# Multi-layer graph network with message passing over block-sorted edges

A Trainium2 kernel in raw Bass, and a series of changes to it. Each change is traced through the code, then its result is given.

The kernel first sorts 200,000 edges by target block and scatters one 53-word record per edge to DRAM: SP loads the edge attributes into two staging halves, the scalar and vector engines pack them into `rec`, and gpsimd scatters `rec` through the indices in `slot_ring`. Each edge pass then runs 408 groups of four 128-edge tiles: SP loads records or indices, gpsimd gathers node rows, PE multiplies the messages with one-hot matrices, and the vector engine adds the sums from `ps_sum` into `accT`. Node products and transposes between the passes work on seven batches of seven blocks, with PE, scalar and vector handing PSUM buffers to each other. Ordering comes from counting semaphores wrapped in `Signal`, with two-, three- and six-deep rings whose thresholds are computed from the group or trip index.

## The inputs

The reference program's inputs, by name, type and shape:

~~~text
x: float32 [6250, 96]
src: int32 [200000]
dst: int32 [200000]
edge_attr_17: float32 [200000, 17]
edge_attr_32: float32 [200000, 32]
L0_gnn_W: float32 [96, 96]
L0_gnn_b: float32 [96]
L1_gnn_mW1: float32 [128, 96]
L1_gnn_mb1: float32 [96]
L1_gnn_mW2: float32 [96, 96]
L1_gnn_mb2: float32 [96]
L1_gnn_gW1: float32 [128, 96]
L1_gnn_gb1: float32 [96]
L1_gnn_gW2: float32 [96, 1]
L1_gnn_gb2: float32 [1]
L1_gnn_uW1: float32 [192, 96]
L1_gnn_ub1: float32 [96]
L1_gnn_uW2: float32 [96, 96]
L1_gnn_ub2: float32 [96]
L1_gnn_ln_g: float32 [96]
L1_gnn_ln_b: float32 [96]
L2_gnn_W1: float32 [96, 17]
L2_gnn_b1: float32 [96]
L2_gnn_W2: float32 [96, 96]
L2_gnn_b2: float32 [96]
L2_gnn_Ws: float32 [96, 96]
L2_gnn_bs: float32 [96]
L2_gnn_Wn: float32 [96, 96]
L2_gnn_bn: float32 [96]
L3_gnn_W_in: float32 [96, 96]
L3_gnn_b_in: float32 [96]
L3_gnn_gcn_W: float32 [3, 96, 96]
L3_gnn_gcn_b: float32 [3, 96]
L3_gnn_W_out: float32 [96, 96]
L3_gnn_b_out: float32 [96]
~~~

## The kernel

This version passes the check below. Parts that the changes do not touch are left out, as marked.

~~~python
import numpy as np
import concourse.bass as bass
from concourse import mybir
from contextlib import ExitStack
F32 = mybir.dt.float32
I32 = mybir.dt.int32
ALU = mybir.AluOpType
ACT = mybir.ActivationFunctionType
AX = mybir.AxisListType
SP, PE, DVE, POOL, ACTE = (mybir.EngineType.SP, mybir.EngineType.PE, mybir.EngineType.DVE,
                           mybir.EngineType.Pool, mybir.EngineType.Activation)
P = 128
N, D, E = 6250, 96, 200000
EA, EB = 32, 17
NB = -(-N // P)
NP = NB * P
FULL = N // P
REST = N - FULL * P
SC = 16
COLS = -(-(-(-E // P)) // SC) * SC
LAST = E - (P - 1) * COLS
assert 0 < LAST <= COLS and LAST % SC == 0
G = 4
GPI = 6
TILES = (COLS * P + NB * (P - 1)) // P
TURNS = -(-TILES // (G * GPI))
Q = TURNS * GPI
T = Q * G
SLOTS = T * P
R_A, R_ONE_A, R_B, R_ONE_B = 0, EA, EA + 1, EA + 1 + EB
R_SRC, R_LANE = R_ONE_B + 1, R_ONE_B + 2
RW = R_LANE + 1
KA, KB = EA + 1, EB + 1
GB = 7
GS = NB // GB
EPS = 1e-5
class Signal:
    def __init__(self, ctx, nc, name):
        self.sem = ctx.enter_context(nc.semaphore(name))
        self.n = 0
def chain(eng, sig, ins):
    ins.then_inc(sig.sem, 1)
    sig.n += 1
    eng.wait_ge(sig.sem, sig.n)
def turns(eng, stages):
    def turn(i):
        for s in range(GPI):
# ... lines 48 to 55 left out
    turn(TURNS)
def wait_past(eng, sem, base, q):
    if isinstance(q, int) and q <= 0:
        return
    eng.wait_ge(sem, base + q)
def graph_kernel(nc, x_in, src_in, dst_in, e17, e32, w):
    out_h = w["out"]
    top = ExitStack()
    with top:
        def sem(name):
            return Signal(top, nc, name)
        def sbuf(name, shape, dt=F32, ctx=top):
            return ctx.enter_context(nc.sbuf_tensor(name, shape, dt))
        rec_h = nc.dram_tensor("edge_records", (SLOTS, RW), F32, kind="Internal").ap()
        tab_h = nc.dram_tensor("node_rows", (NP, D), F32, kind="Internal").ap()
        tab2_h = nc.dram_tensor("node_rows_wide", (NP, 2 * D), F32, kind="Internal").ap()
# ... lines 72 to 156 left out
        def dyn(start, n):
            return bass.ds(start, n)
        sort_ctx = ExitStack()
        with sort_ctx:
            def tmp(name, shape, dt=F32):
                return sbuf(name, shape, dt, sort_ctx)
# ... lines 163 to 184 left out
            FK = 12
# ... lines 186 to 190 left out
            PC = T // 4
            assert T % 4 == 0 and PC <= 512 and T % FK == 0
            with nc.psum_tensor("ps_sort", [P, 6, 512], F32) as ps, nc.Block("sort") as block:
                @block.sync
                def _(sp):
                    sp.wait_ge(vec.sem, 2)
                    for t, a in ((dst_i, dst_in), (src_i, src_in)):
                        lanes = a[0:(P - 1) * COLS].rearrange("(p j) -> p j", j=COLS)
                        last = a[(P - 1) * COLS:E].rearrange("(p j) -> p j", p=1)
                        sp.dma_start(t[0:96, :], lanes[0:96, :]).then_inc(loaded.sem, 16)
                        sp.dma_start(t[96:P - 1, :], lanes[96:P - 1, :]).then_inc(loaded.sem, 16)
                        sp.dma_start(t[P - 1:P, 0:LAST], last).then_inc(loaded.sem, 16)
                    sp.wait_ge(pattern.sem, 1)
                    sp.dma_start(
                        rec_h.rearrange("(p a k) w -> p a (k w)", p=P, k=FK),
                        unused[:, :, :].rearrange("p k w -> p (k w)").unsqueeze(1)
                        .to_broadcast([P, T // FK, FK * RW])).then_inc(filled.sem, 16)
                    sp.wait_ge(filled.sem, 16)
# ... lines 209 to 241 left out
                def _(g):
                    g.iota(iota[:, :], [[1, P]], base=0, channel_multiplier=0,
                           allow_small_or_imprecise_dtypes=True).then_inc(made.sem, 1)
                    g.iota(tile_no[:, :], [[1, T]], base=0, channel_multiplier=0,
                           allow_small_or_imprecise_dtypes=True).then_inc(made.sem, 1)
                    g.memset(ident[:, :], 0.0).then_inc(made.sem, 1)
                    g.memset(ones_p[:, :], 1.0).then_inc(made.sem, 1)
                    g.memset(before[:, :], 1.0).then_inc(made.sem, 1)
                    g.wait_ge(made.sem, 5)
                    g.affine_select(out=ident[:, :], in_=ident[:, :], compare_op=ALU.not_equal, fill=1.0,
                                    base=0, pattern=[[-1, P]], channel_multiplier=1).then_inc(made.sem, 1)
                    g.affine_select(out=before[:, :], in_=before[:, :], compare_op=ALU.is_gt, fill=0.0,
                                    base=0, pattern=[[1, P]], channel_multiplier=-1).then_inc(made.sem, 1)
                    g.memset(block_w[:, :], float(P)).then_inc(made.sem, 1)
                MADE = 8
                @block.vector
                def _(v):
# ... lines 259 to 276 left out
                    with v.Fori(0, NB) as b:
                        v.tensor_scalar(mask[:, :], blk_f[:, :], iota[:, dyn(b, 1)], None, ALU.is_equal,
                                        ALU.add, accum_out=count[:, dyn(b, 1)]).then_inc(vec.sem, 1)
                        v.wait_ge(vec.sem, n0 + b + 1)
                    vec.n = n0 + NB
# ... lines 282 to 303 left out
                    with v.Fori(0, NB) as b:
# ... lines 305 to 307 left out
                        v.tensor_tensor_scan(rank[:, :], ones_c[:, :], mask[:, :], offs[:, dyn(b, 1)],
                                             ALU.mult, ALU.add).then_inc(vec.sem, 1)
                        v.wait_ge(vec.sem, n0 + b * 3 + 2)
                        v.sem_inc(passed_v.sem, 1)
                        v.copy_predicated(pos[:, :], mask[:, :].bitcast(I32), rank[:, :]).then_inc(vec.sem, 1)
                        v.wait_ge(vec.sem, n0 + b * 3 + 3)
                    vec.n = n0 + 3 * NB
                    v.wait_ge(vec.sem, vec.n)
                    chain(v, vec, v.tensor_scalar(pos[:, :], pos[:, :], -1.0, None, ALU.add))
                    chain(v, vec, v.tensor_copy(blk_i[:, :], pos[:, :]))
                    lane4, tile4 = mask[:, :].bitcast(I32), rank[:, :].bitcast(I32)
                    chain(v, vec, v.tensor_scalar(slot_i[:, :], blk_i[:, :], -(G * P), None, ALU.bitwise_and))
                    chain(v, vec, v.tensor_scalar(lane4, blk_i[:, :], P - 1, 2, ALU.bitwise_and,
                                                  ALU.logical_shift_left))
# ... lines 322 to 326 left out
                def _(pe):
                    pe.wait_ge(made.sem, MADE)
                    pe.wait_ge(counted.sem, 1)
                    pe.matmul(ps[:, 0, 0:NB], before[:, :], count[:, :], start=True, stop=True)
                    pe.matmul(ps[:, 1, 0:NB], ones_p[:, :], count[:, :], start=True,
                              stop=True).then_inc(offsets.sem, 1)
                    pe.wait_ge(steps_up.sem, 1)
                    for c in range(4):
                        last = pe.matmul(ps[0:1, 2 + c, 0:PC], block_w[:, :], tile_no[:, c * PC:(c + 1) * PC],
                                         start=True, stop=True)
                    last.then_inc(columns.sem, 1)
            HC = SC // 2
            with nc.Block("scatter") as block:
                a_rows = e32[0:(P - 1) * COLS, :].rearrange("(p j) c -> p j c", j=COLS)
                b_rows = e17[0:(P - 1) * COLS, :].rearrange("(p j) c -> p j c", j=COLS)
                LT = LAST // SC
                ST = COLS // SC
                def both(eng, body):
                    for k in range(2):
                        body(0, k)
                    with eng.Fori(1, ST) as i:
                        for k in range(2):
                            body(i, k)
                @block.sync
                def _(sp):
                    def load(i, k, last):
                        col = i * SC + k * HC
                        sp.wait_ge(packed_a.sem, i * 2 + k + 1)
                        sp.wait_ge(packed_b.sem, i * 2 + k + 1)
                        for st, rows, flat in ((st_a, a_rows, e32), (st_b, b_rows, e17)):
                            sp.dma_start(st[0:96, k], rows[0:96, dyn(col, HC), :]).then_inc(stage_in[k].sem, 16)
                            sp.dma_start(st[96:P - 1, k],
                                         rows[96:P - 1, dyn(col, HC), :]).then_inc(stage_in[k].sem, 16)
                            if last:
                                sp.dma_start(st[P - 1:P, k].rearrange("p j c -> p (j c)"),
                                             flat[dyn(col + (P - 1) * COLS, HC), :]
                                             .rearrange("(o j) c -> o (j c)", o=1)).then_inc(stage_in[k].sem, 16)
                            else:
                                sp.sem_inc(stage_in[k].sem, 16)
                    with sp.Fori(0, LT) as i:
                        load(i, 0, True)
                        load(i, 1, True)
                    with sp.Fori(LT, ST) as i:
                        load(i, 0, False)
                        load(i, 1, False)
                @block.scalar
                def _(a):
                    a.sem_inc(packed_a.sem, 2)
                    def body(i, k):
                        a.wait_ge(stage_in[k].sem, (i + 1) * 96)
                        wait_past(a, scattered[k].sem, 0, i * (16 * HC))
                        a.activation(rec[:, k, :, R_A:R_A + EA], st_a[:, k], ACT.Copy).then_inc(packed_a.sem, 1)
                    both(a, body)
                @block.vector
                def _(v):
                    v.sem_inc(packed_b.sem, 2)
                    n0 = vec.n
                    def body(i, k):
                        cols = dyn(i * SC + k * HC, HC)
                        v.wait_ge(stage_in[k].sem, (i + 1) * 96)
                        wait_past(v, scattered[k].sem, 0, i * (16 * HC))
                        v.tensor_copy(rec[:, k, :, R_B:R_B + EB], st_b[:, k])
                        v.tensor_copy(rec[:, k, :, R_SRC].bitcast(I32), src_i[:, cols])
                        v.tensor_copy(rec[:, k, :, R_LANE], lane_f[:, cols])
                        v.tensor_copy(slot_ring[:, k, :], slot_i[:, cols]).then_inc(packed_b.sem, 1)
                    both(v, body)
                @block.gpsimd
                def _(g):
                    def body(i, k):
                        g.wait_ge(packed_a.sem, i * 2 + k + 3)
                        g.wait_ge(packed_b.sem, i * 2 + k + 3)
                        g.sem_inc(scatter_go.sem, 1)
                        for j in range(HC):
                            g.indirect_dma_start(
                                out=rec_h, out_offset=bass.IndirectOffsetOnAxis(ap=slot_ring[:, k, j:j + 1], axis=0),
                                in_=rec[:, k, j, :], in_offset=None).then_inc(scattered[k].sem, 16)
                    both(g, body)
                    for k in range(2):
                        g.wait_ge(scattered[k].sem, ST * 16 * HC)
        hT = sbuf("hT", [D + 1, NP])
        wide = sbuf("wide", [P, GB, 2 * D])
# ... lines 408 to 410 left out
        uT = sbuf("uT", [D + 1, GB * P])
        with nc.Block("ones") as block:
            @block.gpsimd
            def _(g):
                g.memset(hT[D:D + 1, :], 1.0).then_inc(made.sem, 1)
                g.memset(uT[D:D + 1, :], 1.0).then_inc(made.sem, 1)
            @block.vector
            def _(v):
                v.tensor_tensor(wsT[D:D + 1, :], wsT[D:D + 1, :], bn_row[D:D + 1, :], ALU.add).then_inc(vec.sem, 1)
                vec.n += 1
                v.tensor_scalar(half_gb2[:, :], gb2[:, :], 0.5, None, ALU.mult).then_inc(vec.sem, 1)
                vec.n += 1
                v.wait_ge(vec.sem, vec.n)
        def rows_bc(t):
            return t[:, :].unsqueeze(2).to_broadcast([P, NB, D])
        def norm_steps(block, src, dst, sq, finish, n_done=1):
            @block.vector
            def _(v):
                chain(v, vec, v.reduce_sum(s_sum[:, :], src[:, :, :], AX.X))
                chain(v, vec, v.tensor_scalar(s_sum[:, :], s_sum[:, :], 1.0 / D, None, ALU.mult))
                chain(v, centred, v.tensor_tensor(dst[:, :, :], src[:, :, :], rows_bc(s_sum), ALU.subtract))
                v.wait_ge(squared.sem, centred.n)
                chain(v, vec, v.reduce_sum(s_var[:, :], sq[:, :, :], AX.X))
                chain(v, variance, v.tensor_scalar(s_var[:, :], s_var[:, :], 1.0 / D, EPS, ALU.mult, ALU.add))
                v.wait_ge(deviated.sem, centred.n)
                chain(v, vec, v.reciprocal(s_rstd[:, :], s_std[:, :]))
                finish(v)
            @block.scalar
            def _(a):
                k = squared.n + 1
                a.wait_ge(centred.sem, k)
                a.activation(sq[:, :, :], dst[:, :, :], ACT.Square).then_inc(squared.sem, 1)
                a.wait_ge(variance.sem, k)
                a.activation(s_std[:, :], s_var[:, :], ACT.Sqrt).then_inc(deviated.sem, 1)
                squared.n = deviated.n = k
        def norm_relu(table):
            with nc.Block() as block, nc.sbuf_tensor(nc_name("sq"), [P, NB, D], F32) as sq:
# ... lines 448 to 452 left out
                def _(g):
                    g.memset(accT[:, :], 0.0).then_inc(made.sem, 1)
                if table:
                    @block.sync
                    def _(sp):
                        sp.wait_ge(normed.sem, normed.n)
                        sp.dma_start(tab_v, h[:, :, :]).then_inc(stored.sem, 16)
                        stored.n += 16
                        sp.wait_ge(stored.sem, stored.n)
# ... lines 462 to 465 left out
        def transpose_nodes(src, dstT):
            with nc.psum_tensor(nc_name("psT"), [P, 2, 4, P], F32) as ps, nc.Block() as block:
# ... lines 468 to 470 left out
                def _(pe):
                    for s in range(GS):
                        pe.wait_ge(turned_kept.sem, s + k0)
                        for j in range(GB):
                            last = pe.transpose(ps[0:D, j // 4, j % 4, :],
                                                src[:, s * GB + j, :],
                                                ident[:, :])
                        last.then_inc(turned.sem, 1)
                @block.scalar
                def _(a):
                    with a.Fori(0, GS) as s:
                        a.wait_ge(turned.sem, s + (t0 + 1))
                        a.activation(dstT[0:D, dyn(s * (GB * P), GB * P)], flat[0:D, 0:GB * P],
                                     ACT.Copy).then_inc(turned_kept.sem, 1)
                turned.n += GS
                turned_kept.n += GS
        def node_product(terms, width, reader, use_scalar=False, extra=None):
# ... lines 488 to 490 left out
            with nc.psum_tensor(nc_name("psN"), [P, banks * 512 // pitch, pitch], F32) as ps, \
# ... lines 492 to 494 left out
                def _(pe):
                    for s in range(GS):
                        pe.wait_ge(product_kept.sem, s + k0)
                        for j in range(GB):
                            for n, (rowsT, k, wt) in enumerate(terms):
                                last = pe.matmul(ps[:, j, 0:width], rowsT[0:k, (s * GB + j) * P:(s * GB + j + 1) * P], wt,
                                                 start=(n == 0), stop=(n == len(terms) - 1))
                        last.then_inc(product.sem, 1)
# ... lines 503 to 507 left out
        def edge_pass(kind, table, width, first=False):
            recs = kind != "copy" or first
            ctx = ExitStack()
            with ctx:
                def tmp(name, shape, dt=F32):
                    return sbuf(nc_name(name), shape, dt, ctx)
                def psum(name, shape):
                    return ctx.enter_context(nc.psum_tensor(nc_name(name), shape, F32))
                gw = width + 1 if first else width
                M = D + 1 if (first or kind == "gated") else D
                rows = tmp("rows", [P, GPI, G, gw])
                hots = tmp("hots", [P, 2, G, P])
                ps_sum = psum("ps_sum", [P, 2, G, P])
                if recs:
                    ring = tmp("rec_ring", [P, GPI, G * RW])
                    ring_v = ring[:, :, :].rearrange("p s (j w) -> p s j w", j=G)
                else:
                    idx_ring = tmp("idx_ring", [P, GPI, G], I32)
                if kind == "gated":
                    ps_t = psum("ps_t", [P, 2, 512])
                    ps_e = psum("ps_e", [P, 2, 2, 512])
                    aT = tmp("aT", [KA, 2, 512])
                    act_ring = tmp("act_ring", [P, 3, G, 2, D + 1])
                    z = tmp("z", [P, 3, G])
                    th = tmp("th", [P, 3, G])
                    gate = tmp("gate", [P, 3, G])
                if kind == "filter":
                    ps_t = psum("ps_t", [P, 2, 512])
                    ps_e = psum("ps_e", [P, 2, 512])
                    ps_w = psum("ps_w", [P, 2, G, P])
                    aT = tmp("aT", [KB, 2, 512])
                    hid = tmp("hid", [D + 1, 2, 512])
                    msg = tmp("msg", [P, 3, G, D])
                base = {s: s.n for s in (rec_ready + gathered + [gather_go, fields, hot, summed, added,
                                                                attrT, attrT_kept, edge_mm, edge_used, edge_act,
                                                                edge_mm2, logits, gate_ready, gate1])}
                rows_used = summed if kind == "copy" else edge_used
                block = ctx.enter_context(nc.Block())
                def past(eng, sig, q):
                    wait_past(eng, sig.sem, base[sig], q)
                @block.sync
                def _(sp):
                    def load(q, turn, r):
                        past(sp, rows_used, q - (GPI - 1))
                        if recs:
                            if first:
                                past(sp, fields, q - (GPI - 1))
                            src = rec_groups[dyn(q, 1), :, :].rearrange("o p w -> (o p) w")
                            sp.dma_start(ring[:, r, :], src).then_inc(rec_ready[r].sem, 16)
                        else:
                            sp.dma_start(idx_ring[:, r, :], src_all[:, dyn(q * G, G)]).then_inc(rec_ready[r].sem, 16)
                    turns(sp, [(load, 0)])
                @block.gpsimd
                def _(g):
                    if first:
                        g.memset(rows[:, :, :, D:D + 1], 1.0).then_inc(made.sem, 1)
                    if kind == "gated":
                        g.memset(act_ring[:, :, :, 0, D:D + 1], 1.0).then_inc(made.sem, 1)
                    if kind == "filter":
                        g.memset(hid[D:D + 1, :, :], 1.0).then_inc(made.sem, 1)
                    def gather(q, turn, r):
                        g.wait_ge(rec_ready[r].sem, base[rec_ready[r]] + (turn + 1) * 16)
                        g.sem_inc(gather_go.sem, 1)
                        for j in range(G):
                            idx = ring_v[:, r, j, R_SRC:R_SRC + 1].bitcast(I32) if recs else idx_ring[:, r, j:j + 1]
                            g.indirect_dma_start(
                                out=rows[:, r, j, 0:width], out_offset=None, in_=table,
                                in_offset=bass.IndirectOffsetOnAxis(ap=idx, axis=0)).then_inc(gathered[r].sem, 16)
                    turns(g, [(gather, 0)])
                made.n += 1 if (first or kind != "copy") else 0
                def rows_in(eng, turn, r):
                    eng.wait_ge(gathered[r].sem, base[gathered[r]] + (turn + 1) * (16 * G))
                def make_hots(v, q, turn, r, lag):
                    if first:
                        past(v, fields, q + 1)
                    past(v, summed, q - 1)
                    for j in range(G):
                        lane = lane_all[:, dyn(q * G + j, 1)]
                        if kind == "gated":
                            last = v.tensor_scalar(hots[:, r % 2, j, :], iota[:, :], lane, gate[:, r % 3, j:j + 1],
                                                   ALU.is_equal, ALU.mult)
                        else:
                            last = v.tensor_scalar(hots[:, r % 2, j, :], iota[:, :], lane, None, ALU.is_equal)
                    last.then_inc(hot.sem, 1)
                def sum_targets(pe, q, turn, r, what):
                    past(pe, hot, q + 1)
                    past(pe, added, (q - 1) * G)
                    for j in range(G):
                        last = pe.matmul(ps_sum[0:M, r % 2, j, :], what(r, j), hots[:, r % 2, j, :],
                                         start=True, stop=True)
                    last.then_inc(summed.sem, 1)
                def add_sums(v, q, turn, r):
                    cols = nc.values_load_multi_w_load_instructions(
                        tile_col[0:1, dyn(q * G, G)], [DVE], min_val=0, max_val=(NB - 1) * P,
                        skip_runtime_bounds_check_because="columns of the blocks, at most the last block's")[1]
                    past(v, summed, q + 1)
                    for j in range(G):
                        past(v, added, q * G + j)
                        acc = accT[0:M, dyn(cols[j], P)]
                        v.tensor_tensor(acc, acc, ps_sum[0:M, r % 2, j, :], ALU.add).then_inc(added.sem, 1)
                def transposes(pe, q, turn, r, c0, kk):
                    pe.wait_ge(rec_ready[r].sem, base[rec_ready[r]] + (turn + 1) * 16)
                    past(pe, attrT_kept, q - 1)
                    pe.sem_inc(passed_t.sem, 1)
                    for j in range(G):
                        last = pe.transpose(ps_t[0:kk, r % 2, j * P:(j + 1) * P], ring_v[:, r, j, c0:c0 + kk],
                                            ident[:, :])
                    last.then_inc(attrT.sem, 1)
                def keep_attrT(a, q, turn, r, kk, free):
                    past(a, attrT, q + 1)
                    past(a, free, q - 1)
                    a.activation(aT[:, r % 2, :], ps_t[0:kk, r % 2, :], ACT.Copy).then_inc(attrT_kept.sem, 1)
                if kind == "copy":
                    @block.tensor
                    def _(pe):
                        def work(q, turn, r):
                            rows_in(pe, turn, r)
                            sum_targets(pe, q, turn, r, lambda r, j: rows[:, r, j, 0:M])
                        if first:
                            pe.wait_ge(made.sem, made.n)
                        turns(pe, [(work, 0)])
                    @block.vector
                    def _(v):
                        turns(v, [(lambda q, t, r: make_hots(v, q, t, r, 0), 0),
                                  (lambda q, t, r: add_sums(v, q, t, r), 1)])
                    if first:
                        @block.scalar
                        def _(a):
                            def keep(q, turn, r):
                                a.wait_ge(rec_ready[r].sem, base[rec_ready[r]] + (turn + 1) * 16)
                                a.activation(src_all[:, dyn(q * G, G)], ring_v[:, r, :, R_SRC].bitcast(I32), ACT.Copy)
                                a.activation(lane_all[:, dyn(q * G, G)], ring_v[:, r, :, R_LANE],
                                             ACT.Copy).then_inc(fields.sem, 1)
                            turns(a, [(keep, 0)])
                if kind == "gated":
                    @block.tensor
                    def _(pe):
                        pe.wait_ge(made.sem, made.n)
                        def edge_part(q, turn, r):
                            past(pe, attrT_kept, q + 1)
                            past(pe, edge_used, q - 1)
                            for j in range(G):
                                last = pe.matmul(ps_e[:, r % 2, j // 2, (j % 2) * 2 * D:(j % 2 + 1) * 2 * D],
                                                 aT[:, r % 2, j * P:(j + 1) * P], w1e[:, :], start=True, stop=True)
                            last.then_inc(edge_mm.sem, 1)
                        turns(pe, [(lambda q, t, r: transposes(pe, q, t, r, R_A, KA), 0), (edge_part, 1),
                                   (lambda q, t, r: sum_targets(pe, q, t, r,
                                                                lambda r, j: act_ring[:, r % 3, j, 0, :]), 3)])
                    @block.scalar
                    def _(a):
                        def gelu(q, turn, r):
                            past(a, edge_used, q + 1)
                            v4 = act_ring[:, r % 3, :, :, 0:D].rearrange("p j a d -> p (j a) d")
                            a.activation(v4, v4, ACT.Gelu).then_inc(edge_act.sem, 1)
                        def tanh(q, turn, r):
                            past(a, logits, q + 1)
                            past(a, gate1, q - 2)
                            a.activation(th[:, r % 3, :], z[:, r % 3, :], ACT.Tanh, bias=half_gb2[:, 0:1],
                                         scale=0.5).then_inc(gate_ready.sem, 1)
                        turns(a, [(lambda q, t, r: keep_attrT(a, q, t, r, KA, edge_mm), 0), (gelu, 1), (tanh, 2)])
                    @block.vector
                    def _(v):
                        def combine(q, turn, r):
                            rows_in(v, turn, r)
                            past(v, edge_mm, q + 1)
                            past(v, summed, q - 2)
                            for c in range(2):
                                last = v.tensor_tensor(
                                    act_ring[:, r % 3, 2 * c:2 * c + 2, :, 0:D].rearrange("p j a d -> p (j a) d"),
                                    ps_e[:, r % 2, c, 0:4 * D].rearrange("p (j d) -> p j d", d=D),
                                    rows[:, r, 2 * c:2 * c + 2, :].rearrange("p j (a d) -> p (j a) d", d=D), ALU.add)
                            last.then_inc(edge_used.sem, 1)
                        def dots(q, turn, r):
                            past(v, edge_act, q + 1)
                            for j in range(G):
                                last = v.tensor_tensor_reduce(out=act_ring[:, r % 3, j, 1, 0:D], in0=act_ring[:, r % 3, j, 1, 0:D],
                                                              in1=gw2[:, :], scale=1.0, scalar=0.0, op0=ALU.mult,
                                                              op1=ALU.add, accum_out=z[:, r % 3, j:j + 1])
                            last.then_inc(logits.sem, 1)
                        def hot_gated(q, turn, r):
                            past(v, gate_ready, q + 1)
                            v.tensor_scalar(gate[:, r % 3, :], th[:, r % 3, :], 1.0, None, ALU.add).then_inc(gate1.sem, 1)
                            past(v, gate1, q + 1)
                            make_hots(v, q, turn, r, 3)
                        turns(v, [(lambda q, t, r: add_sums(v, q, t, r), 4), (combine, 1), (dots, 2), (hot_gated, 3)])
                if kind == "filter":
                    @block.tensor
                    def _(pe):
                        pe.wait_ge(made.sem, made.n)
                        def layer1(q, turn, r):
                            past(pe, attrT_kept, q + 1)
                            past(pe, edge_act, q - 1)
                            pe.matmul(ps_e[0:D, r % 2, :], w17[:, :], aT[:, r % 2, :], start=True,
                                      stop=True).then_inc(edge_mm.sem, 1)
                        def layer2(q, turn, r):
                            past(pe, edge_act, q + 1)
                            past(pe, edge_used, q - 1)
                            for j in range(G):
                                last = pe.matmul(ps_w[:, r % 2, j, 0:D], hid[:, r % 2, j * P:(j + 1) * P], w2w[:, :],
                                                 start=True, stop=True)
                            last.then_inc(edge_mm2.sem, 1)
                        turns(pe, [(lambda q, t, r: transposes(pe, q, t, r, R_B, KB), 0), (layer1, 1), (layer2, 2),
                                   (lambda q, t, r: sum_targets(pe, q, t, r, lambda r, j: msg[:, r % 3, j, :]), 3)])
                    @block.scalar
                    def _(a):
                        def relu(q, turn, r):
                            past(a, edge_mm, q + 1)
                            past(a, edge_mm2, q - 1)
                            a.activation(hid[0:D, r % 2, :], ps_e[0:D, r % 2, :], ACT.Relu).then_inc(edge_act.sem, 1)
                        turns(a, [(lambda q, t, r: keep_attrT(a, q, t, r, KB, edge_mm), 0), (relu, 1)])
                    @block.vector
                    def _(v):
                        def times(q, turn, r):
                            rows_in(v, turn, r)
                            past(v, edge_mm2, q + 1)
                            past(v, summed, q - 2)
                            v.tensor_tensor(msg[:, r % 3, :, :], ps_w[:, r % 2, :, 0:D], rows[:, r, :, :],
                                            ALU.mult).then_inc(edge_used.sem, 1)
                        turns(v, [(lambda q, t, r: add_sums(v, q, t, r), 4), (times, 2),
                                  (lambda q, t, r: make_hots(v, q, t, r, 3), 3)])
                for s in rec_ready:
                    s.n += 16 * TURNS
                for s in gathered:
                    s.n += 16 * G * TURNS
                for s in (gather_go, hot, summed):
                    s.n += Q
                added.n += T
                if first:
                    fields.n += Q
                if kind != "copy":
                    for s in (attrT, attrT_kept, edge_mm, edge_used, edge_act):
                        s.n += Q
                if kind == "filter":
                    edge_mm2.n += Q
                if kind == "gated":
                    for s in (logits, gate_ready, gate1):
                        s.n += Q
        made.n = 10
        blocks_of = lambda t, s: t[:, dyn(s * GB, GB), :]
        part_bc = lambda t, s: t[:, dyn(s * GB, GB)].unsqueeze(2).to_broadcast([P, GB, D])
        def vector_reader(steps, n_chain):
            def reader(block, ps, p0):
                @block.vector
                def _(v):
                    v0 = vec.n
                    with v.Fori(0, GS) as s:
                        v.wait_ge(product.sem, s + (p0 + 1))
                        k = [0]
                        def link(ins):
                            k[0] += 1
                            ins.then_inc(vec.sem, 1)
                            v.wait_ge(vec.sem, s * n_chain + (v0 + k[0]))
                        last = steps(v, s, ps, link)
                        assert k[0] == n_chain
                        last.then_inc(product_kept.sem, 1)
                    vec.n = v0 + n_chain * GS
            return reader
        def store(view, src):
            with nc.Block() as block:
                @block.sync
                def _(sp):
                    sp.dma_start(view, src).then_inc(stored.sem, 16)
                    stored.n += 16
                    sp.wait_ge(stored.sem, stored.n)
# ... lines 772 to 774 left out
        def mean_update(v, s, ps, link):
# ... lines 776 to 779 left out
            link(v.tensor_tensor(part[:, :, :], ps[:, 0:GB, 0:D], part_bc(rdeg, s), ALU.mult))
            return v.tensor_tensor(blocks_of(x, s), blocks_of(x, s), part[:, :, :], ALU.add)
        node_product([(accT, D + 1, w0[:, :])], D + 1, vector_reader(mean_update, 5))
        with nc.Block() as block:
            @block.scalar
            def _(a):
                a.activation(dinv[:, :], dinv[:, :], ACT.Sqrt).then_inc(act.sem, 1)
            @block.vector
            def _(v):
                v.wait_ge(act.sem, 1)
                v.reciprocal(dinv[:, :], dinv[:, :]).then_inc(vec.sem, 1)
                vec.n += 1
                v.wait_ge(vec.sem, vec.n)
        norm_relu(False)
        made.n += 1
        transpose_nodes(h, hT)
        def keep_wide(block, ps, p0):
            @block.scalar
            def _(a):
                s0 = stored.n
                with a.Fori(0, GS) as s:
                    a.wait_ge(product.sem, s + (p0 + 1))
                    a.wait_ge(stored.sem, s * 16 + s0)
                    a.activation(wide[:, :, :], ps[:, 0:GB, 0:2 * D], ACT.Copy).then_inc(product_kept.sem, 1)
            @block.sync
            def _(sp):
                k0, s0 = product_kept.n, stored.n
                with sp.Fori(0, GS) as s:
                    sp.wait_ge(product_kept.sem, s + (k0 + 1))
                    sp.dma_start(tab2_v[:, dyn(s * GB, GB), :], wide[:, :, :]).then_inc(stored.sem, 16)
                stored.n += 16 * GS
                sp.wait_ge(stored.sem, stored.n)
        node_product([(hT, D, w1n[:, :])], 2 * D, keep_wide)
        edge_pass("gated", tab2_h, 2 * D)
        with nc.psum_tensor("ps_agg", [P, 2, 512], F32) as ps_a, nc.psum_tensor("ps_hid", [P, 2, 512], F32) as ps_b, \
                nc.psum_tensor("ps_upd", [P, 8, P], F32) as ps_c, nc.Block() as block:
            cuts = ((0, 512), (512, GB * P))
            flat_a = ps_a[:, :, :].rearrange("p a b -> p (a b)")
            flat_b = ps_b[:, :, :].rearrange("p a b -> p (a b)")
            hidden_kept.n += 1
            t0, tk0, h0, hk0, p0, k0 = turned.n, turned_kept.n, hidden.n, hidden_kept.n, product.n, product_kept.n
            @block.tensor
            def _(pe):
                with pe.Fori(0, GS) as s:
                    col = s * (GB * P)
                    pe.wait_ge(turned_kept.sem, s + tk0)
                    for n, (lo, hi) in enumerate(cuts):
                        last = pe.matmul(ps_a[0:D, n, 0:hi - lo], w2m[:, :], accT[:, dyn(col + lo, hi - lo)],
                                         start=True, stop=True)
                    last.then_inc(turned.sem, 1)
                    pe.wait_ge(turned_kept.sem, s + (tk0 + 1))
                    pe.wait_ge(hidden_kept.sem, s + hk0)
                    for n, (lo, hi) in enumerate(cuts):
                        pe.matmul(ps_b[0:D, n, 0:hi - lo], u1x[:, :], hT[0:D, dyn(col + lo, hi - lo)],
                                  start=True, stop=False)
                        last = pe.matmul(ps_b[0:D, n, 0:hi - lo], u1a[:, :], aggT[:, lo:hi], start=False, stop=True)
                    last.then_inc(hidden.sem, 1)
                    pe.wait_ge(hidden_kept.sem, s + (hk0 + 1))
                    pe.wait_ge(product_kept.sem, s + k0)
                    for j in range(GB):
                        last = pe.matmul(ps_c[:, j, 0:D], uT[:, j * P:(j + 1) * P], u2[:, :], start=True, stop=True)
                    last.then_inc(product.sem, 1)
            @block.scalar
            def _(a):
                a.sem_inc(hidden_kept.sem, 1)
                with a.Fori(0, GS) as s:
                    a.wait_ge(turned.sem, s + (t0 + 1))
                    a.activation(aggT[:, :], flat_a[0:D, 0:GB * P], ACT.Copy, scale=0.5).then_inc(turned_kept.sem, 1)
                    a.wait_ge(hidden.sem, s + (h0 + 1))
                    a.activation(uT[0:D, :], flat_b[0:D, 0:GB * P], ACT.Gelu, bias=ub1[:, 0:1])\
                        .then_inc(hidden_kept.sem, 1)
            @block.vector
            def _(v):
                with v.Fori(0, GS) as s:
                    v.wait_ge(product.sem, s + (p0 + 1))
                    v.tensor_tensor(blocks_of(h, s), blocks_of(h, s), ps_c[:, 0:GB, 0:D], ALU.add)\
                        .then_inc(product_kept.sem, 1)
            for sig in (turned, turned_kept, hidden, hidden_kept, product, product_kept):
                sig.n += GS
        def over_d(t):
            return t[:, :].unsqueeze(1).to_broadcast([P, NB, D])
        with nc.Block() as block, nc.sbuf_tensor("sq_l1", [P, NB, D], F32) as sq:
            def finish(v):
                chain(v, vec, v.tensor_tensor(h[:, :, :], h[:, :, :], rows_bc(s_rstd), ALU.mult))
                chain(v, vec, v.tensor_tensor(h[:, :, :], h[:, :, :], over_d(lng), ALU.mult))
                chain(v, vec, v.tensor_tensor(h[:, :, :], h[:, :, :], over_d(lnb), ALU.add))
                chain(v, vec, v.tensor_tensor(x[:, :, :], x[:, :, :], h[:, :, :], ALU.add))
            norm_steps(block, h, h, sq, finish)
        norm_relu(True)
# ... lines 869 to 871 left out
        def relu_add(v, s, ps, link):
            return v.scalar_tensor_tensor(out=blocks_of(x, s), in0=ps[:, 0:GB, 0:D], scalar=0.0,
                                          in1=blocks_of(x, s), op0=ALU.max, op1=ALU.add)
        node_product([(hT, D + 1, wsT[:, :]), (accT, D, wnT[:, :])], D, vector_reader(relu_add, 0))
        norm_relu(False)
        made.n += 1
        transpose_nodes(h, hT)
        cur = h
        scaled = sbuf("scaled", [P, NB, D])
        def enter(v, s, ps, link):
            link(v.tensor_scalar(blocks_of(cur, s), ps[:, 0:GB, 0:D], 0.0, None, ALU.max))
            return v.tensor_tensor(blocks_of(scaled, s), blocks_of(cur, s), part_bc(dinv, s), ALU.mult)
        node_product([(hT, D + 1, winT[:, :])], D, vector_reader(enter, 1))
# ... lines 885 to 897 left out
        def finish_x(v, s, ps, link):
            return v.tensor_tensor(blocks_of(x, s), ps[:, 0:GB, 0:D], blocks_of(x, s), ALU.add)
# ... lines 900 to 902 left out
            def _(sp):
                sp.dma_start(out_h[0:FULL * P, :].rearrange("(b p) d -> p b d", p=P), x[:, 0:FULL, :])\
                    .then_inc(stored.sem, 16)
                sp.dma_start(out_h[FULL * P:N, :], x[0:REST, FULL, :]).then_inc(stored.sem, 16)
                stored.n += 32
                sp.wait_ge(stored.sem, stored.n)
_TURNED = ("L2_gnn_W1", "L2_gnn_W2", "L2_gnn_Ws", "L2_gnn_Wn", "L3_gnn_W_in", "L3_gnn_W_out")
_COLUMN = ("L1_gnn_ub1",)
def kernel(**inputs):
# ... lines 912 to 917 left out
    for name, value in inputs.items():
# ... lines 919 to 931 left out
        aps[name] = nc.dram_tensor(f"in_{name}", a.shape, _mybir.dt.from_np(a.dtype), kind="ExternalInput").ap()
    aps["out"] = nc.dram_tensor("out_x", (N, D), _mybir.dt.float32, kind="ExternalOutput").ap()
# ... lines 934 to 937 left out
~~~

## The check

Each version is built for the chip and then run in the instruction-level simulator with its race detector on. The run must end, and the outputs must be finite and agree with the reference within bounds. A version can fail by a data race (a PSUM bank conflict among them), a semaphore race, a deadlock, NaN or inf, wrong values, a read of memory that it has not written, or a refusal by the build. The simulator fills memory that was never written with NaN and refuses most reads of bytes that still belong to an earlier tile.

## Change 1, to the kernel above

This one passes the check and is taken as given; a later change starts from it.

~~~diff
--- before.py
+++ after.py
@@ -384,7 +384,7 @@
                     def body(i, k):
                         cols = dyn(i * SC + k * HC, HC)
                         v.wait_ge(stage_in[k].sem, (i + 1) * 96)
-                        wait_past(v, scattered[k].sem, 0, i * (16 * HC))
+                        v.wait_ge(scattered[k].sem, i * (16 * HC))
                         v.tensor_copy(rec[:, k, :, R_B:R_B + EB], st_b[:, k])
                         v.tensor_copy(rec[:, k, :, R_SRC].bitcast(I32), src_i[:, cols])
                         v.tensor_copy(rec[:, k, :, R_LANE], lane_f[:, cols])
~~~

## Change 2, to the kernel above

This one passes the check and is taken as given; some later changes start from it.

~~~diff
--- before.py
+++ after.py
@@ -374,7 +374,7 @@
                     a.sem_inc(packed_a.sem, 2)
                     def body(i, k):
                         a.wait_ge(stage_in[k].sem, (i + 1) * 96)
-                        wait_past(a, scattered[k].sem, 0, i * (16 * HC))
+                        a.wait_ge(scattered[k].sem, i * (16 * HC))
                         a.activation(rec[:, k, :, R_A:R_A + EA], st_a[:, k], ACT.Copy).then_inc(packed_a.sem, 1)
                     both(a, body)
                 @block.vector
~~~

## Change 3, to the kernel above

~~~diff
--- before.py
+++ after.py
@@ -591,7 +591,7 @@
                     last.then_inc(hot.sem, 1)
                 def sum_targets(pe, q, turn, r, what):
                     past(pe, hot, q + 1)
-                    past(pe, added, (q - 1) * G)
+                    past(pe, added, q - 1)
                     for j in range(G):
                         last = pe.matmul(ps_sum[0:M, r % 2, j, :], what(r, j), hots[:, r % 2, j, :],
                                          start=True, stop=True)
@@ -816,7 +816,6 @@
             cuts = ((0, 512), (512, GB * P))
             flat_a = ps_a[:, :, :].rearrange("p a b -> p (a b)")
             flat_b = ps_b[:, :, :].rearrange("p a b -> p (a b)")
-            hidden_kept.n += 1
             t0, tk0, h0, hk0, p0, k0 = turned.n, turned_kept.n, hidden.n, hidden_kept.n, product.n, product_kept.n
             @block.tensor
             def _(pe):
@@ -841,7 +840,6 @@
                     last.then_inc(product.sem, 1)
             @block.scalar
             def _(a):
-                a.sem_inc(hidden_kept.sem, 1)
                 with a.Fori(0, GS) as s:
                     a.wait_ge(turned.sem, s + (t0 + 1))
                     a.activation(aggT[:, :], flat_a[0:D, 0:GB * P], ACT.Copy, scale=0.5).then_inc(turned_kept.sem, 1)
~~~

The change sets the `added` threshold in `sum_targets` to `q - 1` and removes the initial increment of `hidden_kept` together with its count. Two things are to be checked: whether `sum_targets` rewrites a half of `ps_sum` only after `add_sums` has read all of it, and whether the waits on `hidden_kept` still order the accesses to `ps_b` and `uT` in every trip.

Group `q` rewrites the half `r % 2` of `ps_sum` that the four adds of group `q - 2` read. Each add raises `added` by 1, so `q - 1` no longer counts those reads. `sum_targets` also waits for `hot` at `q + 1`, raised by the last `tensor_scalar` of group `q`. The stage lists give `make_hots` lag 0 and `add_sums` lag 1 in the copy pass, 3 and 4 in the others, so the vector issues the adds of `q - 2` one step before those hots. The Trainium skill, "PSUM — Partial Sum Buffer", states that VectorE's queue is strict FIFO; the `hot` wait covers the reads.

`hk0` is now the count `hidden_kept` holds on entry. PE's wait for `s + hk0` passes in trip 0; later it needs the `Gelu` of trip `s - 1`, which read `ps_b`. The wait for `s + (hk0 + 1)` needs the `Gelu` that writes `uT`. That `Gelu` waits for `hidden`, raised behind the previous trip's `ps_c` matmuls; matmuls complete in program order, so the old `uT` has been read.

Verdict: it passes the check.

Result: the version passed the check.

## Change 4, on top of change 2

~~~diff
--- before.py
+++ after.py
@@ -342,17 +342,15 @@
                 LT = LAST // SC
                 ST = COLS // SC
                 def both(eng, body):
-                    for k in range(2):
-                        body(0, k)
-                    with eng.Fori(1, ST) as i:
+                    with eng.Fori(0, ST) as i:
                         for k in range(2):
                             body(i, k)
                 @block.sync
                 def _(sp):
                     def load(i, k, last):
                         col = i * SC + k * HC
-                        sp.wait_ge(packed_a.sem, i * 2 + k + 1)
-                        sp.wait_ge(packed_b.sem, i * 2 + k + 1)
+                        sp.wait_ge(packed_a.sem, i * 2 + k)
+                        sp.wait_ge(packed_b.sem, i * 2 + k)
                         for st, rows, flat in ((st_a, a_rows, e32), (st_b, b_rows, e17)):
                             sp.dma_start(st[0:96, k], rows[0:96, dyn(col, HC), :]).then_inc(stage_in[k].sem, 16)
                             sp.dma_start(st[96:P - 1, k],
@@ -384,7 +382,7 @@
                     def body(i, k):
                         cols = dyn(i * SC + k * HC, HC)
                         v.wait_ge(stage_in[k].sem, (i + 1) * 96)
-                        wait_past(v, scattered[k].sem, 0, i * (16 * HC))
+                        v.wait_ge(scattered[k].sem, i * (16 * HC))
                         v.tensor_copy(rec[:, k, :, R_B:R_B + EB], st_b[:, k])
                         v.tensor_copy(rec[:, k, :, R_SRC].bitcast(I32), src_i[:, cols])
                         v.tensor_copy(rec[:, k, :, R_LANE], lane_f[:, cols])
@@ -528,6 +526,7 @@
                     ps_e = psum("ps_e", [P, 2, 2, 512])
                     aT = tmp("aT", [KA, 2, 512])
                     act_ring = tmp("act_ring", [P, 3, G, 2, D + 1])
+                    junk = tmp("junk", [P, D])
                     z = tmp("z", [P, 3, G])
                     th = tmp("th", [P, 3, G])
                     gate = tmp("gate", [P, 3, G])
@@ -591,7 +590,7 @@
                     last.then_inc(hot.sem, 1)
                 def sum_targets(pe, q, turn, r, what):
                     past(pe, hot, q + 1)
-                    past(pe, added, (q - 1) * G)
+                    past(pe, added, q - 1)
                     for j in range(G):
                         last = pe.matmul(ps_sum[0:M, r % 2, j, :], what(r, j), hots[:, r % 2, j, :],
                                          start=True, stop=True)
@@ -602,9 +601,11 @@
                         skip_runtime_bounds_check_because="columns of the blocks, at most the last block's")[1]
                     past(v, summed, q + 1)
                     for j in range(G):
-                        past(v, added, q * G + j)
+                        v.wait_ge(vec.sem, (base_vec + 1) + (q * G + j)) if False else None
                         acc = accT[0:M, dyn(cols[j], P)]
-                        v.tensor_tensor(acc, acc, ps_sum[0:M, r % 2, j, :], ALU.add).then_inc(added.sem, 1)
+                        last = v.tensor_tensor(acc, acc, ps_sum[0:M, r % 2, j, :], ALU.add)
+                    last.then_inc(added.sem, 1)
+                base_vec = vec.n
                 def transposes(pe, q, turn, r, c0, kk):
                     pe.wait_ge(rec_ready[r].sem, base[rec_ready[r]] + (turn + 1) * 16)
                     past(pe, attrT_kept, q - 1)
~~~

The change starts `both` at zero without peeling, lowers `load`'s thresholds by one, makes the vector's `scattered` wait direct, allocates `junk`, and signals `added` once per group with a matching `sum_targets` threshold. Two things are to be checked: whether `load` refills `st_a` and `st_b` only after their last readers, and whether `add_sums` keeps dependent `accT` adds ordered and its increments equal to `added.n`.

`packed_a` starts at 2 through `a.sem_inc(packed_a.sem, 2)` and gains 1 per scalar body. `load(1, 0, True)` refills half 0 of `st_a`, which the scalar's `body(0, 0)` reads, and that body's increment brings the count to 3. The new threshold is `1 * 2 + 0` = 2, met by the initial value with no body finished; `packed_b` is short by one in the same way. SP issues `sp.dma_start(st[0:96, k], ...)` into `st_a` with nothing that places it after `a.activation(rec[:, k, :, R_A:R_A + EA], st_a[:, k], ACT.Copy)`. That write and that read are a data race.

`add_sums` holds two further faults. The expression ending in `if False else None` issues no wait, so successive adds into the same `accT` columns are unordered. One increment per group gives `Q` = 408, while `added.n += T` books 1632. The race on `st_a` is met first, because the "scatter" block precedes every edge pass and `st_a` comes before `st_b` in the loop of `load`.

Verdict: it fails with a data race.

Result: the version failed with a data race.

~~~text
RaceCondition: Single-core race (core 0)
WRITE(st_a) without proper synchronization with prior op READ(st_a) which is Activation instruction #36, but this WRITE is only synchronized with Activation instructions through #35. The current op is SDMA packets on HWDGE queue of SP (qSPDynamicHW) engines 0,1,2,3,4,5,6,7,8,9,10,11,12,13,14,15 (#19 on engine 0).
Prior Instruction I-431 : ACT Activation wait:S[scattered0]>=R[Activation_tmp_428] out=[dt.float32@rec_out_set:[[848, 128], [53, 8], [1, 32]]] in=[dt.float32@st_a_set:[[512, 128], [1, 256]], 0, 1, 0] func=ActivationFunctionType.Copy  update:S[packed_a]++1
[cut]
~~~

## Change 5, on top of change 3

~~~diff
--- before.py
+++ after.py
@@ -342,9 +342,7 @@
                 LT = LAST // SC
                 ST = COLS // SC
                 def both(eng, body):
-                    for k in range(2):
-                        body(0, k)
-                    with eng.Fori(1, ST) as i:
+                    with eng.Fori(0, ST) as i:
                         for k in range(2):
                             body(i, k)
                 @block.sync
@@ -374,7 +372,7 @@
                     a.sem_inc(packed_a.sem, 2)
                     def body(i, k):
                         a.wait_ge(stage_in[k].sem, (i + 1) * 96)
-                        wait_past(a, scattered[k].sem, 0, i * (16 * HC))
+                        a.wait_ge(scattered[k].sem, i * (16 * HC))
                         a.activation(rec[:, k, :, R_A:R_A + EA], st_a[:, k], ACT.Copy).then_inc(packed_a.sem, 1)
                     both(a, body)
                 @block.vector
@@ -384,7 +382,7 @@
                     def body(i, k):
                         cols = dyn(i * SC + k * HC, HC)
                         v.wait_ge(stage_in[k].sem, (i + 1) * 96)
-                        wait_past(v, scattered[k].sem, 0, i * (16 * HC))
+                        v.wait_ge(scattered[k].sem, i * (16 * HC))
                         v.tensor_copy(rec[:, k, :, R_B:R_B + EB], st_b[:, k])
                         v.tensor_copy(rec[:, k, :, R_SRC].bitcast(I32), src_i[:, cols])
                         v.tensor_copy(rec[:, k, :, R_LANE], lane_f[:, cols])
@@ -528,6 +526,7 @@
                     ps_e = psum("ps_e", [P, 2, 2, 512])
                     aT = tmp("aT", [KA, 2, 512])
                     act_ring = tmp("act_ring", [P, 3, G, 2, D + 1])
+                    junk = tmp("junk", [P, D])
                     z = tmp("z", [P, 3, G])
                     th = tmp("th", [P, 3, G])
                     gate = tmp("gate", [P, 3, G])
@@ -602,9 +601,11 @@
                         skip_runtime_bounds_check_because="columns of the blocks, at most the last block's")[1]
                     past(v, summed, q + 1)
                     for j in range(G):
-                        past(v, added, q * G + j)
+                        v.wait_ge(vec.sem, (base_vec + 1) + (q * G + j)) if False else None
                         acc = accT[0:M, dyn(cols[j], P)]
-                        v.tensor_tensor(acc, acc, ps_sum[0:M, r % 2, j, :], ALU.add).then_inc(added.sem, 1)
+                        last = v.tensor_tensor(acc, acc, ps_sum[0:M, r % 2, j, :], ALU.add)
+                    last.then_inc(added.sem, 1)
+                base_vec = vec.n
                 def transposes(pe, q, turn, r, c0, kk):
                     pe.wait_ge(rec_ready[r].sem, base[rec_ready[r]] + (turn + 1) * 16)
                     past(pe, attrT_kept, q - 1)
@@ -680,7 +681,7 @@
                         def dots(q, turn, r):
                             past(v, edge_act, q + 1)
                             for j in range(G):
-                                last = v.tensor_tensor_reduce(out=act_ring[:, r % 3, j, 1, 0:D], in0=act_ring[:, r % 3, j, 1, 0:D],
+                                last = v.tensor_tensor_reduce(out=junk[:, :], in0=act_ring[:, r % 3, j, 1, 0:D],
                                                               in1=gw2[:, :], scale=1.0, scalar=0.0, op0=ALU.mult,
                                                               op1=ALU.add, accum_out=z[:, r % 3, j:j + 1])
                             last.then_inc(logits.sem, 1)
@@ -729,9 +730,8 @@
                     s.n += 16 * TURNS
                 for s in gathered:
                     s.n += 16 * G * TURNS
-                for s in (gather_go, hot, summed):
+                for s in (gather_go, hot, summed, added):
                     s.n += Q
-                added.n += T
                 if first:
                     fields.n += Q
                 if kind != "copy":
~~~

The change unpeels `both`, makes the `scattered` waits direct, has `add_sums` signal `added` once per group with `added.n` advancing by `Q`, and sends the `dots` products to a new buffer `junk`. Two things are to be checked: whether adds in `add_sums` that touch the same `accT` columns are ordered, and whether the repeated writes of `junk` in `dots` are ordered among themselves.

Each of the `G` = 4 adds in `add_sums` reads and writes `accT[0:M, dyn(cols[j], P)]`. The line ending in `if False else None` issues no wait, and only the fourth add raises `added`. The edges are sorted by target block, and `T` = 1632 tiles share at most `NB` = 49 column starts, so in most groups neighbouring tiles carry equal `cols[j]`. The second add then reads the `accT` columns that the first writes, with nothing between them. The Trainium skill, "VectorE: DVE Perf Modes", says that the flush between vector ops does not make a same-engine read-after-write safe. This is a data race on `accT`, although `added.n` does match the `Q` increments.

In `dots` all four reductions write `junk[:, :]`, and only the last one signals, so those writes are unordered too. That fault lies in the gated pass, whose `make_hots` reads `lane_all`. The `first` copy pass fills `lane_all` and runs `add_sums`, so the race on `accT` is met before it.

Verdict: it fails with a data race.

Result: the version failed with a data race.

~~~text
RaceCondition: Single-core race (core 0)
READ(accT) without proper synchronization with prior op WRITE(accT) which is DVE instruction #1036, but this READ is only synchronized with DVE instructions through #1031.
Prior Instruction I-1041 : DVE TensorTensor out=[dt.float32@accT_set:R[DVE_tmp_1044][[6272, 97], [1, 128]]] in=[dt.float32@accT_set:R[DVE_tmp_1044][[6272, 97], [1, 128]], dt.float32@ps_sum_4_set:[[1024, 97], [1, 128]]] op=AluOpType.add 
Current Instruction I-1046 : DVE TensorTensor out=[dt.float32@accT_set:R[DVE_tmp_1049][[6272, 97], [1, 128]]] in=[dt.float32@accT_set:R[DVE_tmp_1049][[6272, 97], [1, 128]], dt.float32@ps_sum_4_set+128:[[1024, 97], [1, 128]]] op=AluOpType.add 
~~~

## Change 6, on top of change 1

~~~diff
--- before.py
+++ after.py
@@ -374,7 +374,7 @@
                     a.sem_inc(packed_a.sem, 2)
                     def body(i, k):
                         a.wait_ge(stage_in[k].sem, (i + 1) * 96)
-                        wait_past(a, scattered[k].sem, 0, i * (16 * HC))
+                        a.wait_ge(scattered[k].sem, i * (16 * HC))
                         a.activation(rec[:, k, :, R_A:R_A + EA], st_a[:, k], ACT.Copy).then_inc(packed_a.sem, 1)
                     both(a, body)
                 @block.vector
@@ -816,7 +816,6 @@
             cuts = ((0, 512), (512, GB * P))
             flat_a = ps_a[:, :, :].rearrange("p a b -> p (a b)")
             flat_b = ps_b[:, :, :].rearrange("p a b -> p (a b)")
-            hidden_kept.n += 1
             t0, tk0, h0, hk0, p0, k0 = turned.n, turned_kept.n, hidden.n, hidden_kept.n, product.n, product_kept.n
             @block.tensor
             def _(pe):
@@ -841,7 +840,6 @@
                     last.then_inc(product.sem, 1)
             @block.scalar
             def _(a):
-                a.sem_inc(hidden_kept.sem, 1)
                 with a.Fori(0, GS) as s:
                     a.wait_ge(turned.sem, s + (t0 + 1))
                     a.activation(aggT[:, :], flat_a[0:D, 0:GB * P], ACT.Copy, scale=0.5).then_inc(turned_kept.sem, 1)
~~~

The scalar scatter body now waits directly on `scattered[k]`, and the initial increment of `hidden_kept` is removed together with its count. Two things are to be checked: whether the scalar's wait passes at `i` zero and later protects `rec` until its scatters complete, and whether the waits on `hidden_kept` still order the accesses to `ps_b` and `uT` in every trip.

At `i` = 0 the scalar's wait compares `scattered[k]` with 0, and a semaphore that starts at 0 and only rises satisfies it. A gpsimd body adds 8 × 16 = 128 to `scattered[k]`. Trip `i` waits for `i * 128`, all scatters of half `k` from trips 0 to `i - 1`; those of trip `i` need `packed_a` at `i * 2 + k + 3`, which includes the scalar's own activation of that trip. The activation therefore writes `rec` after its earlier readers.

With both lines gone, `hk0` equals the count that `hidden_kept` holds on entry. PE's wait for `s + hk0` passes in trip 0, when `ps_b` holds nothing to protect, and in trip `s` needs the `Gelu` of trip `s - 1`, the reader of `ps_b`. The wait for `s + (hk0 + 1)` puts the `uT` reads behind the `Gelu` of trip `s`. That `Gelu` waits for `hidden` at `s + (h0 + 1)`, raised by a matmul behind the `ps_c` matmuls of trip `s - 1`. Matmuls complete in program order, so `uT` is free.

Verdict: it passes the check.

Result: the version passed the check.

## Change 7, on top of change 6

~~~diff
--- before.py
+++ after.py
@@ -342,9 +342,7 @@
                 LT = LAST // SC
                 ST = COLS // SC
                 def both(eng, body):
-                    for k in range(2):
-                        body(0, k)
-                    with eng.Fori(1, ST) as i:
+                    with eng.Fori(0, ST) as i:
                         for k in range(2):
                             body(i, k)
                 @block.sync
@@ -608,7 +606,6 @@
                 def transposes(pe, q, turn, r, c0, kk):
                     pe.wait_ge(rec_ready[r].sem, base[rec_ready[r]] + (turn + 1) * 16)
                     past(pe, attrT_kept, q - 1)
-                    pe.sem_inc(passed_t.sem, 1)
                     for j in range(G):
                         last = pe.transpose(ps_t[0:kk, r % 2, j * P:(j + 1) * P], ring_v[:, r, j, c0:c0 + kk],
                                             ident[:, :])
~~~

The change folds the peeled first trip of `both` into a loop from zero and removes the increment of `passed_t` from `transposes`. Two things are to be checked: whether nothing in the kernel or the check depends on the `passed_t` increment between the waits and the writes of `ps_t`, and whether the `scattered[k]` waits with a loop register pass at zero and protect `rec` afterwards.

In `edge_pass` every `past` looks its signal up in `base`, and `passed_t` is not among the signals listed there. The direct waits of that function name `rec_ready`, `gathered` and `made`, and the counts advanced at its end leave `passed_t` out. The increment thus released no instruction of the pass, and no other printed line names `passed_t`. In PE's stream the waits on `rec_ready[r]` and on `attrT_kept` at `q - 1` still precede the first `pe.transpose`. The half `r % 2` of `ps_t` was last read by `keep_attrT` for group `q - 2`, which raises `attrT_kept` to `q - 1`; `GPI` = 6 is even, so the halves alternate across turns. The writes of `ps_t` remain ordered.

In the scatter loop the register `i` starts at 0, so both engines compare `scattered[k]` with 0 and pass. Each gpsimd body adds 8 × 16 = 128, and trip `i` waits for `i * 128`, the whole of trips 0 to `i - 1`. Gpsimd scatters trip `i` only after both packers have signalled it, so `rec` is protected.

Verdict: it passes the check.

Result: the version passed the check.

## Change 8, on top of change 6

~~~diff
--- before.py
+++ after.py
@@ -342,9 +342,7 @@
                 LT = LAST // SC
                 ST = COLS // SC
                 def both(eng, body):
-                    for k in range(2):
-                        body(0, k)
-                    with eng.Fori(1, ST) as i:
+                    with eng.Fori(0, ST) as i:
                         for k in range(2):
                             body(i, k)
                 @block.sync
@@ -528,6 +526,7 @@
                     ps_e = psum("ps_e", [P, 2, 2, 512])
                     aT = tmp("aT", [KA, 2, 512])
                     act_ring = tmp("act_ring", [P, 3, G, 2, D + 1])
+                    junk = tmp("junk", [P, D])
                     z = tmp("z", [P, 3, G])
                     th = tmp("th", [P, 3, G])
                     gate = tmp("gate", [P, 3, G])
@@ -680,7 +679,7 @@
                         def dots(q, turn, r):
                             past(v, edge_act, q + 1)
                             for j in range(G):
-                                last = v.tensor_tensor_reduce(out=act_ring[:, r % 3, j, 1, 0:D], in0=act_ring[:, r % 3, j, 1, 0:D],
+                                last = v.tensor_tensor_reduce(out=junk[:, :], in0=act_ring[:, r % 3, j, 1, 0:D],
                                                               in1=gw2[:, :], scale=1.0, scalar=0.0, op0=ALU.mult,
                                                               op1=ALU.add, accum_out=z[:, r % 3, j:j + 1])
                             last.then_inc(logits.sem, 1)
~~~

The change runs `both` as one loop from zero and directs the elementwise output of `tensor_tensor_reduce` in `dots` to a new buffer `junk` instead of back into `act_ring`. Two things are to be checked: whether the successive writes of the single `junk` buffer are ordered among themselves, and whether the `scattered[k]` waits pass in the first trip and protect `rec` and `slot_ring` afterwards.

`junk` has the shape `[P, D]`, with no slot index. For each group, `dots` waits once for `edge_act` at `q + 1` and then issues four `v.tensor_tensor_reduce` calls, each with `out=junk[:, :]`. Only the fourth signals, through `last.then_inc(logits.sem, 1)`, and no wait stands between the four. In the version it starts from, each call wrote its own `act_ring[:, r % 3, j, 1, 0:D]`. Now the call for `j` = 1 writes all 96 columns that the call for `j` = 0 writes, with no semaphore ordering the two. The race detector counts that as a data race on `junk`, in the first group of the gated pass. No instruction reads `junk`, and the sums go to separate columns of `z`, so a chip's results would not be harmed.

In the scatter loop the waits at `i` = 0 compare `scattered[k]` with 0 and pass. Trip `i` waits for `i * 128`, the eight DMAs of 16 from each earlier trip, so `rec` and `slot_ring` are safe there.

Verdict: it fails with a data race.

Result: the version failed with a data race.

~~~text
RaceCondition: Single-core race (core 0)
WRITE(junk_18) without proper synchronization with prior op WRITE(junk_18) which is DVE instruction #4346, but this WRITE is only synchronized with DVE instructions through #4343.
Prior Instruction I-2896 : DVE TENSOR_TENSOR_REDUCE wait:S[edge_act]>=1 out=[dt.float32@junk_18_set:[[96, 128], [1, 96]], dt.float32@z_19_set:[[12, 128], [1, 1]]] in=[dt.float32@act_ring_17_set+97:[[2328, 128], [1, 96]], dt.float32@gw2_set:[[96, 128], [1, 96]], 0, 1] isa_opcode=174 verify=True op_name=TENSOR_TENSOR_REDUCE rd1_en=True subdim=0 shape=CustomDveShape.TTSS imm2=0.0 row=1 perf_max=0 stateful=False 
[cut]
~~~

## Change 9, on top of change 2

~~~diff
--- before.py
+++ after.py
@@ -342,9 +342,7 @@
                 LT = LAST // SC
                 ST = COLS // SC
                 def both(eng, body):
-                    for k in range(2):
-                        body(0, k)
-                    with eng.Fori(1, ST) as i:
+                    with eng.Fori(0, ST) as i:
                         for k in range(2):
                             body(i, k)
                 @block.sync
@@ -591,7 +589,7 @@
                     last.then_inc(hot.sem, 1)
                 def sum_targets(pe, q, turn, r, what):
                     past(pe, hot, q + 1)
-                    past(pe, added, (q - 1) * G)
+                    past(pe, added, q - 1)
                     for j in range(G):
                         last = pe.matmul(ps_sum[0:M, r % 2, j, :], what(r, j), hots[:, r % 2, j, :],
                                          start=True, stop=True)
~~~

The change runs `both` as one loop from zero and sets the threshold of the `added` wait in `sum_targets` to `q - 1`. Two things are to be checked: whether the scalar and vector waits on `scattered[k]` pass in the first trip and protect `rec` afterwards, and whether `sum_targets` rewrites a half of `ps_sum` only after `add_sums` has read all of it.

In the loop from 0 the index is a register. The scalar calls `a.wait_ge` directly; the vector's `wait_past` sees a `q` that is no `int` and issues the same wait. At `i` = 0 both compare `scattered[k]` with its starting value 0 and pass. A trip of gpsimd adds 8 × 16 = 128, and trip `i` waits for `i * 128`; its own scatters come only after both engines have packed it. `rec` is overwritten after all earlier reads.

`sum_targets` for group `q` rewrites the half of `ps_sum` read by the adds of group `q - 2`. Four increments per group make `added` at `q - 1` too low to prove those reads. The wait for `hot` at `q + 1` proves them: the lags are 0 for `make_hots` and 1 for `add_sums` in the copy pass, 3 and 4 in the gated and filter passes. The adds of `q - 2` thus precede the hots of `q` by one step on the vector engine, whose queue is strict FIFO. The half has been read in full.

Verdict: it passes the check.

Result: the version passed the check.

## Change 10, on top of change 9

~~~diff
--- before.py
+++ after.py
@@ -382,7 +382,7 @@
                     def body(i, k):
                         cols = dyn(i * SC + k * HC, HC)
                         v.wait_ge(stage_in[k].sem, (i + 1) * 96)
-                        wait_past(v, scattered[k].sem, 0, i * (16 * HC))
+                        v.wait_ge(scattered[k].sem, i * (16 * HC))
                         v.tensor_copy(rec[:, k, :, R_B:R_B + EB], st_b[:, k])
                         v.tensor_copy(rec[:, k, :, R_SRC].bitcast(I32), src_i[:, cols])
                         v.tensor_copy(rec[:, k, :, R_LANE], lane_f[:, cols])
@@ -814,7 +814,6 @@
             cuts = ((0, 512), (512, GB * P))
             flat_a = ps_a[:, :, :].rearrange("p a b -> p (a b)")
             flat_b = ps_b[:, :, :].rearrange("p a b -> p (a b)")
-            hidden_kept.n += 1
             t0, tk0, h0, hk0, p0, k0 = turned.n, turned_kept.n, hidden.n, hidden_kept.n, product.n, product_kept.n
             @block.tensor
             def _(pe):
@@ -839,7 +838,6 @@
                     last.then_inc(product.sem, 1)
             @block.scalar
             def _(a):
-                a.sem_inc(hidden_kept.sem, 1)
                 with a.Fori(0, GS) as s:
                     a.wait_ge(turned.sem, s + (t0 + 1))
                     a.activation(aggT[:, :], flat_a[0:D, 0:GB * P], ACT.Copy, scale=0.5).then_inc(turned_kept.sem, 1)
~~~

The vector scatter body now waits directly on `scattered[k]`, and the initial increment of `hidden_kept` is removed together with its count. Two things are to be checked: whether the waits on `hidden_kept` still order the accesses to `ps_b` and `uT` in every trip, and whether the vector's wait passes at `i` zero and later protects `rec` and `slot_ring` until their scatters complete.

`hk0` is taken from `hidden_kept.n`, and with the extra count and its `sem_inc` both gone it equals what the semaphore holds on entry. In trip 0 PE's wait for `s + hk0` passes, and `ps_b` has no reader yet. In trip `s` it needs the `Gelu` of trip `s - 1`, which has then read `ps_b`. The wait for `s + (hk0 + 1)` holds the `ps_c` matmuls until the `Gelu` of trip `s` has written `uT`. That `Gelu` waits for `hidden`, raised by a matmul issued after the `ps_c` matmuls of trip `s - 1`; matmuls complete in program order, so `uT` is no longer in use. Seven trips give seven increments, as `sig.n += GS` books.

The vector's wait asks for 0 at `i` = 0, which the starting value meets. Later it asks for `i * 128`, eight DMAs of 16 from each earlier trip of half `k`. Gpsimd issues trip `i` only once `packed_b` reaches `i * 2 + k + 3`, after the vector's copies, so `rec` and `slot_ring` stay intact until scattered.

Verdict: it passes the check.

Result: the version passed the check.
